# Start-up path, relaid piece and per-batch weight preparation in the routed-FFN kernel: relaid piece moved from 3 to 1, first two pairs transposed on TensorE, weights split on GpSimd, last store cut in pieces

A Trainium2 kernel in raw Bass, reviewed for correctness before it was run.

## The reference

~~~python
import numpy as np
import jax
import jax.numpy as jnp
def _softmax(x, axis=-1):
    return jax.nn.softmax(x, axis=axis)
def _gelu(x):
    return jax.nn.gelu(x, approximate=True)
def _silu(x):
    return jax.nn.silu(x)
def _sigmoid(x):
    return jax.nn.sigmoid(x)
def _layernorm(x, axis=-1, eps=1e-05):
    m = jnp.mean(x, axis=axis, keepdims=True)
    v = jnp.var(x, axis=axis, keepdims=True)
    return (x - m) / jnp.sqrt(v + eps)
def _scatter_add(tgt, idx, src, axis=0):
    return tgt.at[idx].add(src)
def _segment_sum(src, seg, n):
    return jax.ops.segment_sum(src, seg, n)
kernel_name = 'mk_adaln_ffn_d1_seqx_r2_8be9c0'
def setup_inputs(seed: int=0):
    np.random.seed(seed)
    _w = jnp.asarray
    def _rec_inputs():
        import jax
        import jax.numpy as jnp
        _rk = jax.random.key(seed)
        x = -7.109e-05 + 0.9999 * jax.random.normal(jax.random.fold_in(_rk, 1), (64, 128, 2048), jnp.float32)
        _lenS = 128 - jax.random.randint(jax.random.fold_in(_rk, 7), (64,), 0, max(1, 128 // 4) + 1, jnp.int32)
        _lenS2 = 128 - jax.random.randint(jax.random.fold_in(_rk, 8), (64,), 0, max(1, 128 // 4) + 1, jnp.int32)
        itok_B_0_15 = jax.random.randint(jax.random.fold_in(_rk, 11), (64,), 0, 16, jnp.int32)
        return (x, itok_B_0_15)
    x, itok_B_0_15 = _rec_inputs()
    def _L0_cond_setup():
        import jax, jax.numpy as jnp
        import numpy as np
        B, C, T = (64, 128, 2048)
        S, D = (16, 128)
        key = jax.random.key(seed)
        k1, k2, k3 = jax.random.split(key, 3)
        x = jax.random.normal(k1, (B, C, T), dtype=jnp.float32)
        condition = jax.random.randint(k2, (B,), 0, S, dtype=jnp.int64)
        bound = float(np.sqrt(6.0 / C))
        weights = jax.random.uniform(k3, (S, C, D), dtype=jnp.float32, minval=-bound, maxval=bound)
        return {'x': x, 'condition': condition, 'weights': weights}
    _L0_cond_all = _L0_cond_setup()
    _L0_cond_in = {k: v for k, v in _L0_cond_all.items() if k in ('weights',)}
    del _L0_cond_all
    def _L0_ffn_setup():
        import jax, jax.numpy as jnp
        import numpy as np
        K_TOP = 8
        key = jax.random.key(seed)
        k1, k2, k3 = jax.random.split(key, 3)
        B, S, H, E = (4, 2048, 2048, 64)
        hidden_states = jax.random.normal(k1, (B, S, H), dtype=jnp.float32)
        router_weight = jax.random.normal(k2, (E, H), dtype=jnp.float32)
        router_bias = jnp.zeros((E,), dtype=jnp.float32)
        expert_bias = jax.random.normal(k3, (E, H), dtype=jnp.float32) * 0.1
        return {'hidden_states': hidden_states, 'router_weight': router_weight, 'router_bias': router_bias, 'expert_bias': expert_bias}
    _L0_ffn_all = _L0_ffn_setup()
    _L0_ffn_in = {k: v for k, v in _L0_ffn_all.items() if k in ('router_weight', 'router_bias', 'expert_bias')}
    del _L0_ffn_all
    return {'x': x, 'itok_B_0_15': itok_B_0_15, 'L0_cond_weights': _L0_cond_in['weights'], 'L0_ffn_router_weight': _L0_ffn_in['router_weight'], 'L0_ffn_router_bias': _L0_ffn_in['router_bias'], 'L0_ffn_expert_bias': _L0_ffn_in['expert_bias']}
def reference(x, itok_B_0_15, L0_cond_weights, L0_ffn_router_weight, L0_ffn_router_bias, L0_ffn_expert_bias):
    import jax
    import jax.numpy as jnp
    def _L0_cond_ref(x, condition, weights):
        import jax, jax.numpy as jnp
        import numpy as np
        B, C, T = (64, 128, 2048)
        S, D = (16, 128)
        W = weights[condition]
        return jnp.einsum('bct,bcd->bdt', x, W)
    def _L0_ffn_ref(hidden_states, router_weight, router_bias, expert_bias):
        import jax, jax.numpy as jnp
        import numpy as np
        K_TOP = 8
        B, S, H = hidden_states.shape
        E = router_weight.shape[0]
        T = B * S
        flat = hidden_states.reshape(T, H)
        logits = jnp.einsum('th,eh->te', flat, router_weight) + router_bias
        scores = jax.nn.softmax(logits, axis=-1)
        topk_w, topk_idx = jax.lax.top_k(scores, K_TOP)
        w_sum = topk_w.sum(axis=-1, keepdims=True)
        w_dense = jnp.zeros((T, E), dtype=scores.dtype).at[jnp.arange(T)[:, None], topk_idx].add(topk_w)
        bias_mix = jnp.einsum('te,eh->th', w_dense, expert_bias)
        out = flat * w_sum + bias_mix
        return out.reshape(B, S, H)
    x = x + _L0_ffn_ref(_L0_cond_ref(x, itok_B_0_15, L0_cond_weights), L0_ffn_router_weight, L0_ffn_router_bias, L0_ffn_expert_bias)
    return x
_drawn_inputs = setup_inputs
def setup_inputs(seed=0):
    import zlib
    import numpy as np
    out = dict(_drawn_inputs(seed))
    spreads = {'L0_ffn_router_bias': (0.0, 0.1)}
    factors = {}
    for name, (base, spread) in spreads.items():
        noise = np.random.default_rng([zlib.crc32(name.encode()), seed]).standard_normal(out[name].shape)
        drawn = base * np.exp(spread * noise) if base else spread * noise
        out[name] = jnp.asarray(drawn.astype(out[name].dtype))
    for name, factor in factors.items():
        out[name] = (out[name] * factor).astype(out[name].dtype)
    return out
~~~

## The kernel before

This version passed the check below.

~~~python
from contextlib import ExitStack
import concourse.bass as bass
from concourse import mybir
F32 = mybir.dt.float32
F32R = mybir.dt.float32r
I32 = mybir.dt.int32
ALU = mybir.AluOpType
ACT = mybir.ActivationFunctionType
AX = mybir.AxisListType
P = 128
PIECE = 512
LOWEST = -3.0e38
XRING = 8
UNROLL = 4
RELAID = 1
def adaln_router(nc, x, condition, weights, router_weight, router_bias, expert_bias, out):
    B, C, T = x.shape
    S, _, D = weights.shape
    E = router_weight.shape[0]
    PIECES = T // PIECE
    SLOTS = 2 * PIECES
    BLOCKS = PIECE // P
    TB = T // P
    HALF = T // 2
    PH = PIECES // 2
    PLAIN = PIECES - RELAID
    RUN = RELAID * P
    GROUPS = C // 32
    LOOPS = B // 2 // UNROLL - 1
    assert C == P and D == P and E == 64 and B % (2 * UNROLL) == 0 and PIECES == 4
    with ExitStack() as ctx:
        def sb(name, shape, dt=F32):
            return ctx.enter_context(nc.sbuf_tensor(name, shape, dt))
        def bank(name):
            return ctx.enter_context(nc.psum_tensor(name, [P, PIECE], F32))
        def sem(name):
            return ctx.enter_context(nc.semaphore(name))
        ident = sb("ident", [P, P])
        cond_sb = sb("cond_sb", [1, B], I32)
        bias_sb = sb("bias_sb", [P, E])
        router_hl = sb("router_hl", [P, TB, 2, E], F32R)
        expert_hl = sb("expert_hl", [P, T], F32R)
        w_all_hl = sb("w_all_hl", [P, 2, S, D], F32R)
        x_sb = sb("x_sb", [P, XRING, T])
        x_turn = sb("x_turn", [P, 2, 2, GROUPS, RUN])
        x_hi = sb("x_hi", [P, 2, T], F32R)
        x_lo = sb("x_lo", [P, 2, T], F32R)
        out_sb = sb("out_sb", [P, 2, T])
        w_sb = sb("w_sb", [P, 4, D])
        w_hl = sb("w_hl", [P, 8, 2, D], F32R)
        xt_hi = sb("xt_hi", [P, 2, BLOCKS, 2, P], F32R)
        xt_lo = sb("xt_lo", [P, 2, BLOCKS, 2, P], F32R)
        kept_t_hi = sb("kept_t_hi", [P, 2, 2, P], F32R)
        kept_t_lo = sb("kept_t_lo", [P, 2, 2, P], F32R)
        w_sum = sb("w_sum", [P, 2, 2])
        zt_sb = sb("zt_sb", [P, 2, P])
        z_sb = sb("z_sb", [P, 2, E])
        logits = sb("logits", [P, 2, E])
        rest = sb("rest", [P, 2, E])
        top8 = sb("top8", [P, 2, 8])
        neg_max = sb("neg_max", [P, 2])
        e_all = sb("e_all", [P, 2, E])
        e_rest = sb("e_rest", [P, 2, E])
        e_kept = sb("e_kept", [P, 2, E])
        sums = sb("sums", [P, 2, 2])
        inv_sums = sb("inv_sums", [P, 2, 2])
        kept_twice = sb("kept_twice", [P, 2, 2, E])
        w_all = out_sb[:, 0, :].rearrange("p (s d) -> p s d", s=S)
        expert_sb = out_sb[:, 1, :]
        router_sb = x_sb[0:E, XRING - 1, :]
        xt_ps = [bank(f"xt_ps{i}") for i in range(4)]
        p_ps = [bank(f"p_ps{i}") for i in range(2)]
        zt_ps = bank("zt_ps")
        scores_ps = bank("scores_ps")
        z_ps = scores_ps[:, 0:4 * E]
        logits_ps = scores_ps[:, 4 * E:6 * E]
        kept_t_ps = scores_ps[:, 0:2 * P]
        x_loaded = [sem(f"x_loaded{i}") for i in range(XRING)]
        first_half_loaded = [sem(f"first_half_loaded{i}") for i in range(2)]
        x_turn_loaded = [sem(f"x_turn_loaded{i}") for i in range(2)]
        out_stored = [sem(f"out_stored{i}") for i in range(2)]
        router_loaded = sem("router_loaded")
        w_loaded = sem("w_loaded")
        expert_loaded = sem("expert_loaded")
        bias_loaded = sem("bias_loaded")
        cond_loaded = sem("cond_loaded")
        ident_zero = sem("ident_zero")
        ident_ready = sem("ident_ready")
        router_in_ps = sem("router_in_ps")
        router_hi_ready = sem("router_hi_ready")
        router_ready = sem("router_ready")
        expert_hi_ready = sem("expert_hi_ready")
        expert_ready = sem("expert_ready")
        w_all_hi_ready = sem("w_all_hi_ready")
        w_all_ready = sem("w_all_ready")
        x_lo_ready = sem("x_lo_ready")
        xt_in_ps = sem("xt_in_ps")
        relaid_in_ps = sem("relaid_in_ps")
        xt_hi_ready = sem("xt_hi_ready")
        xt_lo_ready = sem("xt_lo_ready")
        p_ready = sem("p_ready")
        finished = sem("finished")
        routed = sem("routed")
        x_hi_ready = sem("x_hi_ready")
        w_hl_ready = sem("w_hl_ready")
        w_ready = sem("w_ready")
        zt_ready = sem("zt_ready")
        z_in_ps = sem("z_in_ps")
        z_ready = sem("z_ready")
        logits_in_ps = sem("logits_in_ps")
        logits_ready = sem("logits_ready")
        top8_ready = sem("top8_ready")
        rest_ready = sem("rest_ready")
        neg_max_ready = sem("neg_max_ready")
        exp_ready = sem("exp_ready")
        e_kept_ready = sem("e_kept_ready")
        inv_ready = sem("inv_ready")
        kept_ready = sem("kept_ready")
        w_sum_ready = sem("w_sum_ready")
        kept_t_in_ps = sem("kept_t_in_ps")
        kept_t_hi_ready = sem("kept_t_hi_ready")
        kept_t_ready = sem("kept_t_ready")
        def is_loop(m):
            return not isinstance(m, int)
        def wait(eng, s, value):
            if is_loop(value) or value > 0:
                eng.wait_ge(s, value)
        def steps(eng, step):
            for j in range(-UNROLL, 0):
                i = UNROLL + j
                step(0, j, True, i >= 1, i >= 2)
            with eng.Fori(0, LOOPS) as m:
                for j in range(UNROLL):
                    step(m, j, True, True, True)
            step(LOOPS, 0, False, True, True)
            step(LOOPS, 1, False, False, True)
        def first(m, o):
            return not is_loop(m) and 4 * m + o == 0
        def loads(m, o, r):
            return 16 * (m + (2 * o + r) // XRING + 1)
        block = ctx.enter_context(nc.Block())
        @block.sync
        def _(sp):
            def load(m, o, r):
                b = 8 * m + 2 * o + r
                wait(sp, finished, PIECES * (b - XRING + 1))
                place = (2 * o + r) % XRING
                sp.dma_start(x_sb[:, place, :], x[b, :, :]).then_inc(x_loaded[place], 16)
            def store(m, o, r):
                b = 8 * m + 2 * o + r
                for h in range(2):
                    sp.wait_ge(finished, PIECES * b + PH * (h + 1))
                    sp.dma_start(out[b, :, h * HALF:(h + 1) * HALF],
                                 out_sb[:, r, h * HALF:(h + 1) * HALF]).then_inc(out_stored[r], 16)
            x_pairs = x.rearrange("(i r) (g c) t -> i c (r g) t", r=2, c=32)
            def load_turned(m, o):
                i = 4 * m + o
                wait(sp, relaid_in_ps, 2 * RELAID * (i - 1))
                for a in range(GROUPS):
                    t0 = PLAIN * PIECE + a * RUN
                    sp.dma_start(x_turn[32 * a:32 * (a + 1), o % 2, :, :, :].rearrange("p r g s -> p (r g) s"),
                                 x_pairs[i, :, :, t0:t0 + RUN]).then_inc(x_turn_loaded[o % 2], 16)
            sp.dma_start(router_sb, router_weight).then_inc(router_loaded, 16)
            for h, landed in ((0, first_half_loaded), (1, x_loaded)):
                if h == 1:
                    load_turned(0, 0)
                for r in range(2):
                    cols = slice(h * HALF, (h + 1) * HALF)
                    sp.dma_start(x_sb[:, r, cols], x[r, :, cols]).then_inc(landed[r], 16)
            sp.dma_start(cond_sb[:, :], condition).then_inc(cond_loaded, 16)
            sp.dma_start(w_all, weights.rearrange("s c d -> c s d")).then_inc(w_loaded, 16)
            load(0, 1, 0)
            load(0, 1, 1)
            load_turned(0, 1)
            sp.dma_start(bias_sb[:, :], router_bias.to_broadcast([P, E])).then_inc(bias_loaded, 16)
            for r in range(2):
                sp.dma_start(expert_sb[r * E:(r + 1) * E, :], expert_bias).then_inc(expert_loaded, 16)
            load(0, 2, 0)
            load(0, 2, 1)
            load_turned(0, 2)
            sp.wait_ge(router_in_ps, 1)
            for r in range(2):
                load(0, 3, r)
                if r == 0:
                    load_turned(0, 3)
                store(0, 0, r)
            with sp.Fori(0, LOOPS) as m:
                for i in range(UNROLL, 2 * UNROLL):
                    for r in range(2):
                        load(m, i, r)
                        if r == 0:
                            load_turned(m, i)
                        store(m, i - 3, r)
            for o in range(1, UNROLL):
                for r in range(2):
                    store(LOOPS, o, r)
            for s in out_stored:
                sp.wait_ge(s, 16 * B)
        @block.tensor
        def _(pe):
            def transposes(m, o, v):
                r, n = v % 2, v // 2
                if n >= PLAIN:
                    return
                if first(m, o) and n == 0:
                    pe.wait_ge(first_half_loaded[r], 16)
                if n == (PH if first(m, o) else 0):
                    pe.wait_ge(x_loaded[(2 * o + r) % XRING], loads(m, o, r))
                wait(pe, xt_lo_ready, SLOTS * (4 * m + o) + v - 3)
                for q in range(BLOCKS):
                    c0 = n * PIECE + q * P
                    last = pe.transpose(xt_ps[v % 4][:, q * P:(q + 1) * P],
                                        x_sb[:, (2 * o + r) % XRING, c0:c0 + P], ident[:, :])
                last.then_inc(xt_in_ps, 1)
            def route(m, o, n):
                i = 4 * m + o
                if n == 0:
                    wait(pe, zt_ready, i)
                pe.wait_ge(xt_lo_ready, SLOTS * i + 2 * n + 2)
                for q in range(BLOCKS):
                    t = n * BLOCKS + q
                    for xt in (xt_hi, xt_lo):
                        last = pe.matmul(zt_ps[:, 0:2 * P],
                                         router_hl[:, t, :, :].rearrange("p a e -> p (a e)"),
                                         xt[:, n % 2, q, :, :].rearrange("p r c -> p (r c)"),
                                         start=(t == 0 and xt is xt_hi),
                                         stop=(t == TB - 1 and xt is xt_lo))
                last.then_inc(routed, 1)
            def turn_z(m, o):
                i = 4 * m + o
                wait(pe, kept_t_ready, i)
                wait(pe, logits_ready, i)
                pe.wait_ge(zt_ready, i + 1)
                for r in range(2):
                    last = pe.transpose(z_ps[:, r * 2 * E:(r + 1) * 2 * E], zt_sb[:, r, :], ident[:, :])
                last.then_inc(z_in_ps, 1)
            def score(m, o):
                i = 4 * m + o
                pe.wait_ge(w_ready, 2 * i + 2)
                pe.wait_ge(z_ready, i + 1)
                for r in range(2):
                    last = pe.matmul(logits_ps[:, r * E:(r + 1) * E], w_sb[:, (2 * o + r) % 4, :],
                                     z_sb[:, r, :], start=True, stop=True)
                last.then_inc(logits_in_ps, 1)
            def turn_kept(m, o):
                i = 4 * m + o
                pe.wait_ge(kept_ready, 2 * i + 2)
                for r in range(2):
                    last = pe.transpose(kept_t_ps[:, r * P:(r + 1) * P],
                                        kept_twice[:, r, :, :].rearrange("p a e -> p (a e)"), ident[:, :])
                last.then_inc(kept_t_in_ps, 1)
            def project(m, o, v):
                r, n = v // PIECES, v % PIECES
                b = 8 * m + 2 * o + r
                pe.wait_ge(x_lo_ready, PIECES * b + n + 1)
                wait(pe, finished, PIECES * b + n - 1)
                acc = p_ps[n % 2][:, :]
                cols = slice(n * PIECE, (n + 1) * PIECE)
                w = w_hl[:, (2 * o + r) % 8, :, :]
                if n == 0:
                    pe.wait_ge(w_hl_ready, b + 1)
                pe.matmul(acc, w[:, 0, :], x_hi[:, r, cols], start=True, stop=False)
                pe.matmul(acc, w[:, 0, :], x_lo[:, r, cols], start=False, stop=False)
                pe.matmul(acc, w[:, 1, :], x_hi[:, r, cols], start=False, stop=False)
                if v == 0:
                    pe.wait_ge(kept_t_ready, 4 * m + o + 1)
                pe.matmul(acc, kept_t_hi[:, o % 2, r, :], expert_hl[:, cols], start=False, stop=False)
                pe.matmul(acc, kept_t_lo[:, o % 2, r, :], expert_hl[:, cols],
                          start=False, stop=True).then_inc(p_ready, 1)
            pe.wait_ge(ident_ready, 1)
            pe.wait_ge(router_loaded, 16)
            for t in range(TB):
                q = t % (TB // 2)
                if t < PLAIN * BLOCKS:
                    block_of_router = router_sb[:, t * P:(t + 1) * P]
                else:
                    j = t - PLAIN * BLOCKS
                    block_of_router = router_sb[:, PLAIN * PIECE:T].rearrange("e (k j) -> e j k", k=P)[:, j, :]
                last = pe.transpose(p_ps[t // (TB // 2)][:, q * E:(q + 1) * E], block_of_router, ident[0:E, 0:E])
            last.then_inc(router_in_ps, 1)
            def step(m, j, new, mid, old):
                i = UNROLL + j
                for v in range(SLOTS):
                    if new:
                        transposes(m, i, v)
                    if mid and v == 3:
                        score(m, i - 1)
                    if mid and v == 7:
                        turn_kept(m, i - 1)
                    if old:
                        if i == 2 and v == 0:
                            pe.wait_ge(expert_ready, 1)
                        project(m, i - 2, v)
                    if mid and v == 1:
                        turn_z(m, i - 1)
                    if mid and v == 0:
                        route(m, i - 1, PIECES - 1)
                    if new and v in ((2, 4, 6) if old else (3, 5, 7)):
                        if i == 0 and v == 3:
                            pe.wait_ge(router_ready, 2)
                        route(m, i, v // 2 - 1)
            steps(pe, step)
        @block.scalar
        def _(act):
            def xt_high(m, o, v):
                r, n = v % 2, v // 2
                i = 4 * m + o
                if n < PLAIN:
                    act.wait_ge(xt_in_ps, 2 * PLAIN * i + v + 1)
                else:
                    act.wait_ge(relaid_in_ps, 2 * RELAID * i + v - 2 * PLAIN + 1)
                wait(act, routed, PIECES * i + n - 1)
                act.copy(xt_hi[:, n % 2, :, r, :],
                         xt_ps[v % 4][:, :].rearrange("p (q c) -> p q c", c=P)).then_inc(xt_hi_ready, 1)
            def x_high(m, o, r, h):
                b = 8 * m + 2 * o + r
                act.wait_ge(x_loaded[(2 * o + r) % XRING], loads(m, o, r))
                wait(act, p_ready, PIECES * (b - 1))
                cols = slice(h * HALF, (h + 1) * HALF)
                act.copy(x_hi[:, r, cols], x_sb[:, (2 * o + r) % XRING, cols]).then_inc(x_hi_ready, 1)
            def zt_copy(m, o):
                i = 4 * m + o
                act.wait_ge(routed, PIECES * (i + 1))
                act.copy(zt_sb[:, :, :], zt_ps[:, 0:2 * P].rearrange("p (r c) -> p r c", r=2)).then_inc(zt_ready, 1)
            def exponentials(m, o):
                i = 4 * m + o
                wait(act, inv_ready, i)
                act.wait_ge(neg_max_ready, i + 1)
                for r in range(2):
                    act.activation(e_all[:, r, :], logits[:, r, :], ACT.Exp, bias=neg_max[:, r:r + 1],
                                   accum_out=sums[:, 1, r:r + 1]).then_inc(exp_ready, 1)
                act.wait_ge(rest_ready, 2 * i + 2)
                for r in range(2):
                    act.activation(e_rest[:, r, :], rest[:, r, :], ACT.Exp,
                                   bias=neg_max[:, r:r + 1]).then_inc(exp_ready, 1)
            def kept_high(m, o):
                i = 4 * m + o
                wait(act, p_ready, SLOTS * (i - 1))
                act.wait_ge(kept_t_in_ps, i + 1)
                act.copy(kept_t_hi[:, o % 2, :, :],
                         kept_t_ps.rearrange("p (r c) -> p r c", r=2)).then_inc(kept_t_hi_ready, 1)
            def norm(m, o):
                i = 4 * m + o
                wait(act, kept_t_in_ps, i)
                act.wait_ge(inv_ready, i + 1)
                for r in range(2):
                    act.mul(kept_twice[:, r, :, :], e_kept[:, r, :].unsqueeze(1).to_broadcast([P, 2, E]),
                            inv_sums[:, 0, r:r + 1]).then_inc(kept_ready, 1)
                wait(act, finished, SLOTS * (i - 1))
                for r in range(2):
                    act.mul(w_sum[:, o % 2, r:r + 1], sums[:, 0, r:r + 1],
                            inv_sums[:, 1, r:r + 1]).then_inc(w_sum_ready, 1)
            act.wait_ge(router_in_ps, 1)
            for g in range(2):
                act.copy(router_hl[:, g * TB // 2:(g + 1) * TB // 2, 0, :],
                         p_ps[g][:, :].rearrange("p (t e) -> p t e", e=E)).then_inc(router_hi_ready, 1)
            def step(m, j, new, mid, old):
                i = UNROLL + j
                for v in range(SLOTS):
                    if i == 0 and v == 7:
                        act.wait_ge(w_loaded, 16)
                        act.copy(w_all_hl[:, 0, :, :], w_all).then_inc(w_all_hi_ready, 1)
                    if i == 1 and v == 4:
                        act.wait_ge(expert_loaded, 32)
                        act.copy(expert_hl[:, :], expert_sb).then_inc(expert_hi_ready, 1)
                    if mid and v == 1:
                        zt_copy(m, i - 1)
                    if new:
                        xt_high(m, i, v)
                    if mid and v == 6:
                        norm(m, i - 1)
                    if mid and v == 7:
                        kept_high(m, i - 1)
                    if old and v in (0, 2):
                        x_high(m, i - 2, 1, v // 2)
                    if mid and v in (5, 6):
                        x_high(m, i - 1, 0, v - 5)
                    if mid and v == 4:
                        exponentials(m, i - 1)
            steps(act, step)
        @block.vector
        def _(dve):
            def xt_low(m, o, v):
                r, n = v % 2, v // 2
                dve.wait_ge(xt_hi_ready, SLOTS * (4 * m + o) + v + 1)
                dve.tensor_tensor(xt_lo[:, n % 2, :, r, :], xt_ps[v % 4][:, :].rearrange("p (q c) -> p q c", c=P),
                                  xt_hi[:, n % 2, :, r, :].bitcast(F32), ALU.subtract).then_inc(xt_lo_ready, 1)
            def relay(m, o, v):
                r, k = v % 2, v // 2 - PLAIN
                i = 4 * m + o
                if v == 2 * PLAIN:
                    dve.wait_ge(x_turn_loaded[o % 2], 16 * GROUPS * (2 * m + o // 2 + 1))
                wait(dve, xt_lo_ready, SLOTS * i + v - 3)
                dve.transpose(xt_ps[v % 4][:, :].rearrange("p (q g c) -> p q g c", g=GROUPS, c=32),
                              x_turn[:, o % 2, r, :, :].rearrange("p g (c q) -> p q g c", c=32)[
                                  :, k * BLOCKS:(k + 1) * BLOCKS, :, :]
                              ).then_inc(relaid_in_ps, 1)
            def z_sum(m, o):
                dve.wait_ge(z_in_ps, 4 * m + o + 1)
                dve.tensor_reduce(z_sb[:, :, :], z_ps.rearrange("p (r a e) -> p r e a", r=2, a=2),
                                  AX.X, ALU.add).then_inc(z_ready, 1)
            def add_bias(m, o):
                i = 4 * m + o
                dve.wait_ge(logits_in_ps, i + 1)
                wait(dve, exp_ready, 4 * i)
                dve.tensor_tensor(logits[:, :, :], logits_ps.rearrange("p (r e) -> p r e", r=2),
                                  bias_sb[:, :].unsqueeze(1).to_broadcast([P, 2, E]),
                                  ALU.add).then_inc(logits_ready, 1)
            def top(m, o):
                for r in range(2):
                    dve.max(top8[:, r, :], logits[:, r, :]).then_inc(top8_ready, 1)
                dve.wait_ge(top8_ready, 2 * (4 * m + o) + 2)
                dve.tensor_scalar(neg_max[:, :], top8[:, :, 0], -1.0, None,
                                  ALU.mult).then_inc(neg_max_ready, 1)
                for r in range(2):
                    dve.match_replace(rest[:, r, :], top8[:, r, :], logits[:, r, :],
                                      LOWEST).then_inc(rest_ready, 1)
            def keep(m, o):
                i = 4 * m + o
                dve.wait_ge(exp_ready, 4 * i + 4)
                for r in range(2):
                    dve.scalar_tensor_tensor(e_kept[:, r, :], e_all[:, r, :], 1.0, e_rest[:, r, :],
                                             ALU.mult, ALU.subtract,
                                             accum_out=sums[:, 0, r:r + 1]).then_inc(e_kept_ready, 1)
                dve.wait_ge(e_kept_ready, 2 * i + 2)
                dve.reciprocal(inv_sums[:, :, :], sums[:, :, :]).then_inc(inv_ready, 1)
            def kept_low(m, o):
                dve.wait_ge(kept_t_hi_ready, 4 * m + o + 1)
                dve.tensor_tensor(kept_t_lo[:, o % 2, :, :],
                                  kept_t_ps.rearrange("p (r c) -> p r c", r=2),
                                  kept_t_hi[:, o % 2, :, :].bitcast(F32), ALU.subtract).then_inc(kept_t_ready, 1)
            def finish(m, o, v):
                r, n = v // PIECES, v % PIECES
                cols = slice(n * PIECE, (n + 1) * PIECE)
                if v == 0:
                    dve.wait_ge(w_sum_ready, 2 * (4 * m + o) + 2)
                if n == 0:
                    wait(dve, out_stored[r], 32 * (4 * m + o))
                dve.wait_ge(p_ready, SLOTS * (4 * m + o) + v + 1)
                dve.scalar_tensor_tensor(out_sb[:, r, cols], p_ps[n % 2][:, :], w_sum[:, o % 2, r:r + 1],
                                         x_sb[:, (2 * o + r) % XRING, cols],
                                         ALU.mult, ALU.add).then_inc(finished, 1)
            for g in range(2):
                dve.wait_ge(router_hi_ready, g + 1)
                dve.tensor_tensor(router_hl[:, g * TB // 2:(g + 1) * TB // 2, 1, :],
                                  p_ps[g][:, :].rearrange("p (t e) -> p t e", e=E),
                                  router_hl[:, g * TB // 2:(g + 1) * TB // 2, 0, :].bitcast(F32),
                                  ALU.subtract).then_inc(router_ready, 1)
            def step(m, j, new, mid, old):
                i = UNROLL + j
                for v in range(SLOTS):
                    if i == 1 and v == 0:
                        dve.wait_ge(w_all_hi_ready, 1)
                        dve.tensor_tensor(w_all_hl[:, 1, :, :], w_all, w_all_hl[:, 0, :, :].bitcast(F32),
                                          ALU.subtract).then_inc(w_all_ready, 1)
                    if i == 1 and v == 5:
                        dve.wait_ge(expert_hi_ready, 1)
                        dve.tensor_tensor(expert_hl[E:2 * E, :], expert_sb[E:2 * E, :],
                                          expert_hl[E:2 * E, :].bitcast(F32),
                                          ALU.subtract).then_inc(expert_ready, 1)
                    if new:
                        xt_low(m, i, v)
                    if mid and v == 7:
                        kept_low(m, i - 1)
                    if mid and v == 2:
                        z_sum(m, i - 1)
                    if mid and v == 3:
                        if i == 1:
                            dve.wait_ge(bias_loaded, 16)
                        add_bias(m, i - 1)
                        dve.wait_ge(logits_ready, 4 * m + i)
                    if mid and v == 5:
                        keep(m, i - 1)
                    if old:
                        if i == 2 and v == 0:
                            dve.wait_ge(w_all_ready, 1)
                            dve.wait_ge(expert_ready, 1)
                        finish(m, i - 2, v)
                    if mid and v == 3:
                        top(m, i - 1)
                    if new and 2 * PLAIN <= v + 2 < SLOTS:
                        relay(m, i, v + 2)
            steps(dve, step)
        @block.gpsimd
        def _(pool):
            pool.memset(ident[:, :], 0.0).then_inc(ident_zero, 1)
            pool.wait_ge(ident_zero, 1)
            pool.affine_select(out=ident[:, :], in_=ident[:, :], compare_op=ALU.not_equal, fill=1.0, base=0,
                               pattern=[[-1, P]], channel_multiplier=1).then_inc(ident_ready, 1)
            pool.wait_ge(cond_loaded, 16)
            pool.wait_ge(w_all_ready, 1)
            def pick_weights(m, o, r):
                b = 8 * m + 2 * o + r
                w = w_hl[:, (2 * o + r) % 8, :, :]
                wait(pool, p_ready, PIECES * (b - 7))
                s = pool.value_load(cond_sb[0:1, bass.ds(b, 1)], min_val=0, max_val=S - 1)
                pool.tensor_copy(w, w_all_hl[:, :, bass.ds(s, 1), :].rearrange("p h a d -> p h (a d)")
                                 .bitcast(F32)).then_inc(w_hl_ready, 1)
                pool.wait_ge(w_hl_ready, b + 1)
                wait(pool, logits_in_ps, 4 * m + o - 1)
                pool.tensor_tensor(w_sb[:, (2 * o + r) % 4, :], w[:, 0, :].bitcast(F32),
                                   w[:, 1, :].bitcast(F32), ALU.add).then_inc(w_ready, 1)
            def x_low(m, o, r):
                b = 8 * m + 2 * o + r
                for n in range(PIECES):
                    cols = slice(n * PIECE, (n + 1) * PIECE)
                    if n % PH == 0:
                        pool.wait_ge(x_hi_ready, 2 * b + n // PH + 1)
                    pool.tensor_tensor(x_lo[:, r, cols], x_sb[:, (2 * o + r) % XRING, cols],
                                       x_hi[:, r, cols].bitcast(F32), ALU.subtract).then_inc(x_lo_ready, 1)
            def step(m, j, new, mid, old):
                i = UNROLL + j
                if old:
                    x_low(m, i - 2, 1)
                if new:
                    for r in range(2):
                        pick_weights(m, i, r)
                if mid:
                    x_low(m, i - 1, 0)
            steps(pool, step)
_INS = ["x", "itok_B_0_15", "L0_cond_weights", "L0_ffn_router_weight", "L0_ffn_router_bias", "L0_ffn_expert_bias"]
def kernel(**inputs):
    import numpy as np
    import concourse.bacc as bacc
    from concourse.bass_utils import run_bass_kernel_spmd
    nc = bacc.Bacc("TRN2", target_bir_lowering=False, num_devices=1)
    arrays, aps = {}, []
    for name in _INS:
        a = np.ascontiguousarray(inputs[name])
        if a.ndim == 1:
            a = a.reshape(1, -1)
        arrays[name] = a
        aps.append(nc.dram_tensor(name, a.shape, mybir.dt.from_np(a.dtype), kind="ExternalInput").ap())
    shape = inputs["x"].shape
    aps.append(nc.dram_tensor("out", shape, F32, kind="ExternalOutput").ap())
    adaln_router(nc, *aps)
    r = run_bass_kernel_spmd(nc, [arrays], core_ids=[0])
    return r.results[0]["out"]
~~~

## The change

The change shortens the kernel's start and end. The first two pairs transpose every piece on TensorE, so no re-laid DMA is needed before work begins. From pair 2 on, VectorE re-lays piece 1 instead of piece 3. The condition weights stay in fp32 in their own buffer, and GpSimd picks and splits only the matrix each batch needs; it also takes over the low half of the expert bias. The last batch is stored piece by piece so that its output leaves as soon as each piece is finished.

~~~diff
--- before.py
+++ after.py
@@ -11,9 +11,10 @@
 PIECE = 512
 LOWEST = -3.0e38
 XRING = 8
 UNROLL = 4
-RELAID = 1
+EARLY = 2
+TURNED = 1
 def adaln_router(nc, x, condition, weights, router_weight, router_bias, expert_bias, out):
     B, C, T = x.shape
     S, _, D = weights.shape
     E = router_weight.shape[0]
@@ -22,10 +23,10 @@
     BLOCKS = PIECE // P
     TB = T // P
     HALF = T // 2
     PH = PIECES // 2
-    PLAIN = PIECES - RELAID
-    RUN = RELAID * P
+    PLAIN = PIECES - 1
+    RUN = P
     GROUPS = C // 32
     LOOPS = B // 2 // UNROLL - 1
     assert C == P and D == P and E == 64 and B % (2 * UNROLL) == 0 and PIECES == 4
     with ExitStack() as ctx:
@@ -39,9 +40,9 @@
         cond_sb = sb("cond_sb", [1, B], I32)
         bias_sb = sb("bias_sb", [P, E])
         router_hl = sb("router_hl", [P, TB, 2, E], F32R)
         expert_hl = sb("expert_hl", [P, T], F32R)
-        w_all_hl = sb("w_all_hl", [P, 2, S, D], F32R)
+        w_all = sb("w_all", [P, S, D])
         x_sb = sb("x_sb", [P, XRING, T])
         x_turn = sb("x_turn", [P, 2, 2, GROUPS, RUN])
         x_hi = sb("x_hi", [P, 2, T], F32R)
         x_lo = sb("x_lo", [P, 2, T], F32R)
@@ -64,9 +65,8 @@
         e_kept = sb("e_kept", [P, 2, E])
         sums = sb("sums", [P, 2, 2])
         inv_sums = sb("inv_sums", [P, 2, 2])
         kept_twice = sb("kept_twice", [P, 2, 2, E])
-        w_all = out_sb[:, 0, :].rearrange("p (s d) -> p s d", s=S)
         expert_sb = out_sb[:, 1, :]
         router_sb = x_sb[0:E, XRING - 1, :]
         xt_ps = [bank(f"xt_ps{i}") for i in range(4)]
         p_ps = [bank(f"p_ps{i}") for i in range(2)]
@@ -78,8 +78,9 @@
         x_loaded = [sem(f"x_loaded{i}") for i in range(XRING)]
         first_half_loaded = [sem(f"first_half_loaded{i}") for i in range(2)]
         x_turn_loaded = [sem(f"x_turn_loaded{i}") for i in range(2)]
         out_stored = [sem(f"out_stored{i}") for i in range(2)]
+        last_stored = sem("last_stored")
         router_loaded = sem("router_loaded")
         w_loaded = sem("w_loaded")
         expert_loaded = sem("expert_loaded")
         bias_loaded = sem("bias_loaded")
@@ -90,10 +91,8 @@
         router_hi_ready = sem("router_hi_ready")
         router_ready = sem("router_ready")
         expert_hi_ready = sem("expert_hi_ready")
         expert_ready = sem("expert_ready")
-        w_all_hi_ready = sem("w_all_hi_ready")
-        w_all_ready = sem("w_all_ready")
         x_lo_ready = sem("x_lo_ready")
         xt_in_ps = sem("xt_in_ps")
         relaid_in_ps = sem("relaid_in_ps")
         xt_hi_ready = sem("xt_hi_ready")
@@ -135,8 +134,10 @@
             step(LOOPS, 0, False, True, True)
             step(LOOPS, 1, False, False, True)
         def first(m, o):
             return not is_loop(m) and 4 * m + o == 0
+        def early(m, o):
+            return not is_loop(m) and 4 * m + o < EARLY
         def loads(m, o, r):
             return 16 * (m + (2 * o + r) // XRING + 1)
         block = ctx.enter_context(nc.Block())
         @block.sync
@@ -154,25 +155,22 @@
                                  out_sb[:, r, h * HALF:(h + 1) * HALF]).then_inc(out_stored[r], 16)
             x_pairs = x.rearrange("(i r) (g c) t -> i c (r g) t", r=2, c=32)
             def load_turned(m, o):
                 i = 4 * m + o
-                wait(sp, relaid_in_ps, 2 * RELAID * (i - 1))
+                wait(sp, relaid_in_ps, 2 * (i - EARLY - 1))
                 for a in range(GROUPS):
-                    t0 = PLAIN * PIECE + a * RUN
+                    t0 = TURNED * PIECE + a * RUN
                     sp.dma_start(x_turn[32 * a:32 * (a + 1), o % 2, :, :, :].rearrange("p r g s -> p (r g) s"),
                                  x_pairs[i, :, :, t0:t0 + RUN]).then_inc(x_turn_loaded[o % 2], 16)
             sp.dma_start(router_sb, router_weight).then_inc(router_loaded, 16)
             for h, landed in ((0, first_half_loaded), (1, x_loaded)):
-                if h == 1:
-                    load_turned(0, 0)
                 for r in range(2):
                     cols = slice(h * HALF, (h + 1) * HALF)
                     sp.dma_start(x_sb[:, r, cols], x[r, :, cols]).then_inc(landed[r], 16)
-            sp.dma_start(cond_sb[:, :], condition).then_inc(cond_loaded, 16)
-            sp.dma_start(w_all, weights.rearrange("s c d -> c s d")).then_inc(w_loaded, 16)
             load(0, 1, 0)
             load(0, 1, 1)
-            load_turned(0, 1)
+            sp.dma_start(cond_sb[:, :], condition).then_inc(cond_loaded, 16)
+            sp.dma_start(w_all[:, :, :], weights.rearrange("s c d -> c s d")).then_inc(w_loaded, 16)
             sp.dma_start(bias_sb[:, :], router_bias.to_broadcast([P, E])).then_inc(bias_loaded, 16)
             for r in range(2):
                 sp.dma_start(expert_sb[r * E:(r + 1) * E, :], expert_bias).then_inc(expert_loaded, 16)
             load(0, 2, 0)
@@ -192,26 +190,35 @@
                             load_turned(m, i)
                         store(m, i - 3, r)
             for o in range(1, UNROLL):
                 for r in range(2):
-                    store(LOOPS, o, r)
-            for s in out_stored:
-                sp.wait_ge(s, 16 * B)
+                    if (o, r) != (UNROLL - 1, 1):
+                        store(LOOPS, o, r)
+            for n in range(PIECES):
+                cols = slice(n * PIECE, (n + 1) * PIECE)
+                sp.wait_ge(finished, PIECES * (B - 1) + n + 1)
+                sp.dma_start(out[B - 1, :, cols], out_sb[:, 1, cols]).then_inc(last_stored, 16)
+            sp.wait_ge(last_stored, 16 * PIECES)
+            for r in range(2):
+                sp.wait_ge(out_stored[r], 16 * (B - 2 * r))
         @block.tensor
         def _(pe):
             def transposes(m, o, v):
                 r, n = v % 2, v // 2
-                if n >= PLAIN:
+                if n == TURNED and not early(m, o):
                     return
                 if first(m, o) and n == 0:
                     pe.wait_ge(first_half_loaded[r], 16)
                 if n == (PH if first(m, o) else 0):
                     pe.wait_ge(x_loaded[(2 * o + r) % XRING], loads(m, o, r))
                 wait(pe, xt_lo_ready, SLOTS * (4 * m + o) + v - 3)
                 for q in range(BLOCKS):
                     c0 = n * PIECE + q * P
-                    last = pe.transpose(xt_ps[v % 4][:, q * P:(q + 1) * P],
-                                        x_sb[:, (2 * o + r) % XRING, c0:c0 + P], ident[:, :])
+                    block_of_x = x_sb[:, (2 * o + r) % XRING, c0:c0 + P]
+                    if n == TURNED:
+                        block_of_x = x_sb[:, (2 * o + r) % XRING, n * PIECE:(n + 1) * PIECE].rearrange(
+                            "c (k j) -> c j k", k=P)[:, q, :]
+                    last = pe.transpose(xt_ps[v % 4][:, q * P:(q + 1) * P], block_of_x, ident[:, :])
                 last.then_inc(xt_in_ps, 1)
             def route(m, o, n):
                 i = 4 * m + o
                 if n == 0:
@@ -235,9 +242,9 @@
                     last = pe.transpose(z_ps[:, r * 2 * E:(r + 1) * 2 * E], zt_sb[:, r, :], ident[:, :])
                 last.then_inc(z_in_ps, 1)
             def score(m, o):
                 i = 4 * m + o
-                pe.wait_ge(w_ready, 2 * i + 2)
+                pe.wait_ge(w_ready, 4 * i + 4)
                 pe.wait_ge(z_ready, i + 1)
                 for r in range(2):
                     last = pe.matmul(logits_ps[:, r * E:(r + 1) * E], w_sb[:, (2 * o + r) % 4, :],
                                      z_sb[:, r, :], start=True, stop=True)
@@ -270,23 +277,28 @@
             pe.wait_ge(ident_ready, 1)
             pe.wait_ge(router_loaded, 16)
             for t in range(TB):
                 q = t % (TB // 2)
-                if t < PLAIN * BLOCKS:
+                if t // BLOCKS == TURNED:
+                    block_of_router = router_sb[:, TURNED * PIECE:(TURNED + 1) * PIECE].rearrange(
+                        "e (k j) -> e j k", k=P)[:, t % BLOCKS, :]
+                else:
                     block_of_router = router_sb[:, t * P:(t + 1) * P]
-                else:
-                    j = t - PLAIN * BLOCKS
-                    block_of_router = router_sb[:, PLAIN * PIECE:T].rearrange("e (k j) -> e j k", k=P)[:, j, :]
                 last = pe.transpose(p_ps[t // (TB // 2)][:, q * E:(q + 1) * E], block_of_router, ident[0:E, 0:E])
             last.then_inc(router_in_ps, 1)
             def step(m, j, new, mid, old):
                 i = UNROLL + j
                 for v in range(SLOTS):
-                    if new:
+                    if new and i == 2 and v < 4:
+                        if v == 0:
+                            for ahead in range(4):
+                                transposes(m, i, ahead)
+                            turn_kept(m, 0)
+                    elif new:
                         transposes(m, i, v)
                     if mid and v == 3:
                         score(m, i - 1)
-                    if mid and v == 7:
+                    if mid and v == 7 and i != 1:
                         turn_kept(m, i - 1)
                     if old:
                         if i == 2 and v == 0:
                             pe.wait_ge(expert_ready, 1)
@@ -304,12 +316,14 @@
         def _(act):
             def xt_high(m, o, v):
                 r, n = v % 2, v // 2
                 i = 4 * m + o
-                if n < PLAIN:
-                    act.wait_ge(xt_in_ps, 2 * PLAIN * i + v + 1)
+                if early(m, o):
+                    act.wait_ge(xt_in_ps, SLOTS * i + v + 1)
+                elif n == TURNED:
+                    act.wait_ge(relaid_in_ps, 2 * (i - EARLY) + v - 2 * TURNED + 1)
                 else:
-                    act.wait_ge(relaid_in_ps, 2 * RELAID * i + v - 2 * PLAIN + 1)
+                    act.wait_ge(xt_in_ps, 2 * EARLY + 2 * PLAIN * i + (v if n < TURNED else v - 2) + 1)
                 wait(act, routed, PIECES * i + n - 1)
                 act.copy(xt_hi[:, n % 2, :, r, :],
                          xt_ps[v % 4][:, :].rearrange("p (q c) -> p q c", c=P)).then_inc(xt_hi_ready, 1)
             def x_high(m, o, r, h):
@@ -356,12 +370,9 @@
                          p_ps[g][:, :].rearrange("p (t e) -> p t e", e=E)).then_inc(router_hi_ready, 1)
             def step(m, j, new, mid, old):
                 i = UNROLL + j
                 for v in range(SLOTS):
-                    if i == 0 and v == 7:
-                        act.wait_ge(w_loaded, 16)
-                        act.copy(w_all_hl[:, 0, :, :], w_all).then_inc(w_all_hi_ready, 1)
-                    if i == 1 and v == 4:
+                    if i == 1 and v == 5:
                         act.wait_ge(expert_loaded, 32)
                         act.copy(expert_hl[:, :], expert_sb).then_inc(expert_hi_ready, 1)
                     if mid and v == 1:
                         zt_copy(m, i - 1)
@@ -385,16 +396,15 @@
                 dve.wait_ge(xt_hi_ready, SLOTS * (4 * m + o) + v + 1)
                 dve.tensor_tensor(xt_lo[:, n % 2, :, r, :], xt_ps[v % 4][:, :].rearrange("p (q c) -> p q c", c=P),
                                   xt_hi[:, n % 2, :, r, :].bitcast(F32), ALU.subtract).then_inc(xt_lo_ready, 1)
             def relay(m, o, v):
-                r, k = v % 2, v // 2 - PLAIN
-                i = 4 * m + o
-                if v == 2 * PLAIN:
-                    dve.wait_ge(x_turn_loaded[o % 2], 16 * GROUPS * (2 * m + o // 2 + 1))
+                r = v % 2
+                i = 4 * m + o
+                if v == 2 * TURNED:
+                    dve.wait_ge(x_turn_loaded[o % 2], 16 * GROUPS * (2 * m + o // 2))
                 wait(dve, xt_lo_ready, SLOTS * i + v - 3)
                 dve.transpose(xt_ps[v % 4][:, :].rearrange("p (q g c) -> p q g c", g=GROUPS, c=32),
-                              x_turn[:, o % 2, r, :, :].rearrange("p g (c q) -> p q g c", c=32)[
-                                  :, k * BLOCKS:(k + 1) * BLOCKS, :, :]
+                              x_turn[:, o % 2, r, :, :].rearrange("p g (c q) -> p q g c", c=32)
                               ).then_inc(relaid_in_ps, 1)
             def z_sum(m, o):
                 dve.wait_ge(z_in_ps, 4 * m + o + 1)
                 dve.tensor_reduce(z_sb[:, :, :], z_ps.rearrange("p (r a e) -> p r e a", r=2, a=2),
@@ -448,17 +458,8 @@
                                   ALU.subtract).then_inc(router_ready, 1)
             def step(m, j, new, mid, old):
                 i = UNROLL + j
                 for v in range(SLOTS):
-                    if i == 1 and v == 0:
-                        dve.wait_ge(w_all_hi_ready, 1)
-                        dve.tensor_tensor(w_all_hl[:, 1, :, :], w_all, w_all_hl[:, 0, :, :].bitcast(F32),
-                                          ALU.subtract).then_inc(w_all_ready, 1)
-                    if i == 1 and v == 5:
-                        dve.wait_ge(expert_hi_ready, 1)
-                        dve.tensor_tensor(expert_hl[E:2 * E, :], expert_sb[E:2 * E, :],
-                                          expert_hl[E:2 * E, :].bitcast(F32),
-                                          ALU.subtract).then_inc(expert_ready, 1)
                     if new:
                         xt_low(m, i, v)
                     if mid and v == 7:
                         kept_low(m, i - 1)
@@ -472,14 +473,13 @@
                     if mid and v == 5:
                         keep(m, i - 1)
                     if old:
                         if i == 2 and v == 0:
-                            dve.wait_ge(w_all_ready, 1)
                             dve.wait_ge(expert_ready, 1)
                         finish(m, i - 2, v)
                     if mid and v == 3:
                         top(m, i - 1)
-                    if new and 2 * PLAIN <= v + 2 < SLOTS:
+                    if new and (v + 2) // 2 == TURNED and not early(m, i):
                         relay(m, i, v + 2)
             steps(dve, step)
         @block.gpsimd
         def _(pool):
@@ -487,20 +487,27 @@
             pool.wait_ge(ident_zero, 1)
             pool.affine_select(out=ident[:, :], in_=ident[:, :], compare_op=ALU.not_equal, fill=1.0, base=0,
                                pattern=[[-1, P]], channel_multiplier=1).then_inc(ident_ready, 1)
             pool.wait_ge(cond_loaded, 16)
-            pool.wait_ge(w_all_ready, 1)
+            pool.wait_ge(w_loaded, 16)
             def pick_weights(m, o, r):
                 b = 8 * m + 2 * o + r
                 w = w_hl[:, (2 * o + r) % 8, :, :]
+                full = w_sb[:, (2 * o + r) % 4, :]
+                wait(pool, logits_in_ps, 4 * m + o - 1)
                 wait(pool, p_ready, PIECES * (b - 7))
                 s = pool.value_load(cond_sb[0:1, bass.ds(b, 1)], min_val=0, max_val=S - 1)
-                pool.tensor_copy(w, w_all_hl[:, :, bass.ds(s, 1), :].rearrange("p h a d -> p h (a d)")
-                                 .bitcast(F32)).then_inc(w_hl_ready, 1)
-                pool.wait_ge(w_hl_ready, b + 1)
-                wait(pool, logits_in_ps, 4 * m + o - 1)
-                pool.tensor_tensor(w_sb[:, (2 * o + r) % 4, :], w[:, 0, :].bitcast(F32),
-                                   w[:, 1, :].bitcast(F32), ALU.add).then_inc(w_ready, 1)
+                for place in (full, w[:, 0, :]):
+                    pool.tensor_copy(place, w_all[:, bass.ds(s, 1), :].rearrange("p a d -> p (a d)")).then_inc(w_ready, 1)
+                pool.wait_ge(w_ready, 2 * b + 2)
+                pool.tensor_tensor(w[:, 1, :], full, w[:, 0, :].bitcast(F32),
+                                   ALU.subtract).then_inc(w_hl_ready, 1)
+            def expert_low():
+                pool.wait_ge(expert_hi_ready, 1)
+                pool.wait_ge(w_hl_ready, 4)
+                pool.tensor_tensor(expert_hl[E:2 * E, :], expert_sb[E:2 * E, :],
+                                   expert_hl[E:2 * E, :].bitcast(F32), ALU.subtract).then_inc(expert_ready, 1)
+                pool.wait_ge(expert_ready, 1)
             def x_low(m, o, r):
                 b = 8 * m + 2 * o + r
                 for n in range(PIECES):
                     cols = slice(n * PIECE, (n + 1) * PIECE)
@@ -514,8 +521,10 @@
                     x_low(m, i - 2, 1)
                 if new:
                     for r in range(2):
                         pick_weights(m, i, r)
+                if i == 1:
+                    expert_low()
                 if mid:
                     x_low(m, i - 1, 0)
             steps(pool, step)
 _INS = ["x", "itok_B_0_15", "L0_cond_weights", "L0_ffn_router_weight", "L0_ffn_router_bias", "L0_ffn_expert_bias"]
~~~

## The check

The check is the build for the chip, then a run in the instruction-level simulator with its race detector on. The run must end, and the outputs must be finite and agree with the reference within bounds. The ways it can end:

A. it passes
B. a data race: two accesses to the same memory (SBUF, PSUM or DRAM) that nothing orders, a PSUM bank conflict among them
C. a semaphore race: a wait that different increments can meet, or an increment or clear that is not ordered with a wait and can change what the wait sees
D. deadlock or hang: instructions wait on each other for ever, whether the build finds the cycle, the simulator stops, or the run times out
E. NaN or inf turns up in an output or on the way
F. wrong values: finite, but they differ from the reference by more than the check allows
G. a read of memory that was never written or still holds another tile's data, or an access out of bounds
H. the build refuses the kernel: no space, an operand or instruction that the hardware rules do not allow, or a check of the builder such as low-precision accumulation
I. the chip stops the program with an error

## The review, before the run

**Transpose counts.** Pairs 0 and 1 each increment `xt_in_ps` 8 times, later pairs 6 times. Before pair i≥2 the count is 16+6(i−2) = 6i+4, which is `2 * EARLY + 2 * PLAIN * i`. The slot offset `v if n < TURNED else v - 2` gives 1, 2 for v=0, 1 and 3 to 6 for v=4 to 7. `relaid_in_ps` at v=2 is 2(i−2)+1. All match.

**x_turn.** Pair i reuses the buffer of pair i−2. `2 * (i - EARLY - 1)` is 2 at pair 4, which is both relays of pair 2. `16 * GROUPS * (2 * m + o // 2)` is 64 for pairs 2 and 3, 128 for pair 4, and 256 for pair 8 (loads of 2, 4, 6, 8). No later load on that semaphore can be in flight during the wait.

**PSUM banks `xt_ps[2]`, `xt_ps[3]`.** The relay for v=2, 3 waits for `xt_lo_ready` 8i−1 and 8i, the last reads of the previous pair's v=6, 7. The next TensorE writer, v=6, waits for 8i+3. Safe.

**Layout.** The relay puts t = 512+4k+q on partition k. The early TensorE path uses `"c (k j) -> c j k"` over columns 512:1024, and the router blocks t=4..7 use the same permutation. All three agree. In pair 0, piece 1 lies inside the first half, already covered by `first_half_loaded`.

**Deadlock at the moved `turn_kept(m, 0)`.** ACT blocks in `kept_high(0)` and VectorE in `kept_low(0)` at step 1, v=7. TensorE reaches `turn_kept` after `transposes(2,0)` and `(2,1)`, which need `xt_lo_ready` 13 and 14. Those come before the block, as does `kept_ready` 2 (from `norm`, v=6). `project(0,0)` then gets `kept_t_ready`. In steady state, relay(i,2) follows `finish(i-2,0)`, which needs only the even batch's `x_lo`, produced one step earlier. No cycle.

**Weights.** There are two `w_ready` increments per batch. GpSimd's wait of 2b+2 and `score`'s wait of 4i+4 are exact. `project` waits for `w_hl_ready` b+1, which follows both copies. `w_hl` reuse is covered by `p_ready` 4(b−7), and TensorE's reads of `w_sb` by `logits_in_ps` p−1. `w_loaded` precedes every pick.

**Least trusted: `w_sb` reuse within GpSimd.** The subtract for b reads `full`, and the copy for b+4 overwrites it. For odd b, the subtract's own `w_hl_ready` increment is not waited on before that copy. However, GpSimd waits in between for `w_ready` of b+1, raised by later instructions on the same 128 partitions. Each Q7 core also keeps program order over its own 16 partitions, as the Trainium skill's GPSIMD Engine Reference describes. It holds unless the detector refuses in-order completion. The one narrower instruction, `expert_low`, is fenced by `w_hl_ready` 4 before and `expert_ready` 1 after.

**Expert buffer.** `expert_hl` goes ACT → `expert_hi_ready` → GpSimd → `expert_ready`. TensorE and VectorE both wait for that at i=2, v=0, before `finish` overwrites `out_sb[:, 1]`. `w_all` has left `out_sb[:, 0]`, so dropping `w_all_ready` loses nothing.

**Stores.** `out_stored[0]` reaches 32·2·16 = 1024 and `out_stored[1]` 31·2·16 = 992, matching `16 * (B - 2 * r)`. `last_stored` reaches 64. The last pieces wait for `finished` 253 to 256. VectorE's last `out_stored[1]` wait, 32·31 = 992, is still reachable.

**Space, dtypes, numerics.** `w_all` takes 8 KiB per partition where `w_all_hl` took 16. GpSimd copies from fp32 to `F32R` and subtracts into `F32R` were already present. `w_sb` is now the exact weight, so scores do not worsen. If the `F32R` copy rounded differently, only the projection would feel it, slightly.

**Unwritten reads.** All four partition groups of `x_turn` are loaded before a relay, and early pairs never read it.

Chances: A 86%, B 6%, C 2%, D 2%, E 0.5%, F 1.5%, G 0.5%, H 1%, I 0.5%.

Forecast: A

## The result

The version passed the check. It also gave the right result on a Trainium2 chip.

## Why

No run with a part left out is shown, so the reasons come from the code. The check and the chip run confirm only the whole. Every slip below is counted out, not run.

**Transpose counts.** Pairs 0 and 1 raise `xt_in_ps` by 8 each and later pairs by 6. Before pair i≥2 the count is 6i+4, which is `2 * EARLY + 2 * PLAIN * i`. From v=4 on, `v - 2` skips the two relaid slots. With plain `v`, ACT at v=5 would wait for 6i+10, which pair i reaches with its transposes of v=7. On TensorE those lie behind `route` at v=6, which waits for `xt_lo_ready` 8i+6, and VectorE raises that after the blocked copy. That is a hang.

**The relaid buffer.** `wait(sp, relaid_in_ps, 2 * (i - EARLY - 1))` asks for 2 at pair 4, the two relays of pair 2. The old expression would ask for 2 already at pair 2, before any relay exists, and those relays need that load. Likewise `16 * GROUPS * (2 * m + o // 2)` is 64 for pair 2. The old `+ 1` would make it 128 and wait for pair 4's load, itself behind pair 2's relays.

**PSUM banks 2 and 3.** The relay of v=2 waits for `xt_lo_ready` 8i−1, the last read of the previous pair's v=6. TensorE writes that bank again after 8i+3. VectorE and TensorE therefore never touch it unordered.

**The moved `turn_kept(m, 0)`.** On TensorE it stands after `transposes` of pair 2, v=0 and 1 (v=2 and 3 return at once), and before `project`. Those two need `xt_lo_ready` 13 and 14. On VectorE all 16 of pairs 0 and 1 precede `kept_low` of pair 0, so the values arrive. Four slots is the limit: v=4 would need 17, which comes from `xt_low` of pair 2, behind that `kept_low`, which waits on `turn_kept` through ACT. Placed after `project`, which waits for `kept_t_ready`, it would hang as well.

**Relay behind a store.** On VectorE the relay of pair p, v=2, follows `finish` of pair p−2, which waits for the stores of pair p−3. On sync, the store of p−3 follows `load_turned` of p, which needs relays only through pair p−2. Those ran two steps earlier, so the chain has no cycle.

**Weights.** Each batch raises `w_ready` twice, so `4 * i + 4` covers both batches of the pair. The old `2 * i + 2` would be met after the first batch alone in pair 0, and before either batch of the pair in later pairs. `w_hl_ready` comes from the subtract, which waits for `2 * b + 2`, so `project` sees both halves. TensorE's reads of `w_sb` are closed by `logits_in_ps`.

**Expert bias.** ACT raises `expert_hi_ready`, GpSimd raises `expert_ready`, and both TensorE and VectorE wait for it before `finish` writes `out_sb[:, 1]`. `w_all` now has its own buffer, so the dropped wait guarded nothing that remains.

**Layout.** Relay, early transposes and router all put t = 512+4k+q on partition k. A router left permuted on piece 3 would give wrong scores.

**Ending.** `out_stored[1]` ends at 31·32 = 992, which is `16 * (B - 2 * r)`. Waiting for `16 * B` = 1024 there would never end.

**Not settled.** For odd b from 5 on (`w_hl_ready` 4 in `expert_low` covers b=1 and 3), the GpSimd subtract reads `w_sb`, and the copy for b+4 overwrites it. No GpSimd wait names that subtract; GpSimd's own order and its waits on later `w_ready` increments stand between. The pass shows this is accepted, but not which rule the detector credits. No timing is shown.

## On a chip

The simulator pass does not show that GpSimd's reuse of `w_sb` without a wait on the subtract is safe between the engine's eight cores. The Trainium skill's GPSIMD Engine Reference says consecutive instructions are no barrier between cores but each core serves its own 16 partitions, and here, by the code, reads and overwrites cover the same 128 partitions. The chip run gave the right result, which supports this without proving it for every timing.

## The review in hindsight

The forecast was right. The deciding step was to count each changed semaphore with real numbers: 6i+4 for `xt_in_ps`, 2 at pair 4 for `relaid_in_ps`, 64 and 128 for `x_turn_loaded`, and 1024 and 992 for the stores. The trace of the moved `turn_kept` in code order over three engines closed the most likely hang.

There is one real gap. The review says relay(i,2) follows `finish(i-2,0)`, "which needs only the even batch's `x_lo`". That is too narrow. `finish` also waits for `w_sum_ready` and `out_stored[r]`, and `project` ahead of it waits for `kept_t_ready` and `w_hl_ready`. The `out_stored` wait leads to sync, where the store stands behind `load_turned`, which itself waits for relays. That loop had to be shown open: `load_turned` of pair p needs relays only through p−2.

The `w_sb` reuse was rightly named as the weakest place. It was left resting on engine order and on GpSimd's waits on later `w_ready` increments.

## What to carry to other kernels

When the first trips of a loop take another path than the rest, recount every semaphore of both paths: the offset at the switch, the per-trip step, and the first trip that waits at all. When an instruction is moved past others on one engine, list the values it and its new neighbours wait for, and find where each is raised in the other engines' code order. Follow such chains through the DMA queue too, since a store can stand behind a load that waits for compute. When a last transfer moves to its own semaphore, lower the final wait on the old one by the same amount.
